# A change to a kernel

A Trainium2 kernel in raw Bass. Each change is traced through the code before it is run; then its result is given, and at the end why.

## The inputs

The reference program's inputs, by name, type and shape:

~~~text
x: float32 [1250, 512]
src: int32 [20000]
dst: int32 [20000]
edge_attr_4: float32 [20000, 4]
edge_attr_8: float32 [20000, 8]
L0_gnn_Wq: float32 [512, 512]
L0_gnn_Wk: float32 [512, 512]
L0_gnn_Wv: float32 [512, 512]
L0_gnn_Wo: float32 [512, 512]
L0_gnn_ln1_g: float32 [512]
L0_gnn_ln1_b: float32 [512]
L0_gnn_ln2_g: float32 [512]
L0_gnn_ln2_b: float32 [512]
L0_gnn_W1: float32 [512, 256]
L0_gnn_b1: float32 [256]
L0_gnn_W2: float32 [256, 512]
L0_gnn_b2: float32 [512]
L0_ffn_gate_w: float32 [8, 512]
L0_ffn_gate_b: float32 [8]
L0_ffn_w1: float32 [8, 512, 2048]
L0_ffn_b1: float32 [8, 2048]
L0_ffn_w2: float32 [8, 2048, 512]
L0_ffn_b2: float32 [8, 512]
L1_gnn_W_up0: float32 [128, 128]
L1_gnn_W_up1: float32 [128, 128]
L1_gnn_W_mlp1: float32 [8, 64]
L1_gnn_W_mlp2: float32 [64, 64]
L1_gnn_W_mlp3: float32 [64, 64]
L1_gnn_W_mlp4: float32 [64, 512]
L1_gnn_W_out0: float32 [256, 128]
L1_gnn_W_out1: float32 [256, 128]
L1_ffn_Wr_sp: float32 [512, 8]
L1_ffn_br_sp: float32 [8]
L1_ffn_Wr_fq: float32 [512, 8]
L1_ffn_br_fq: float32 [8]
L1_ffn_Ws1: float32 [512, 256]
L1_ffn_bs1: float32 [256]
L1_ffn_Ws2: float32 [256, 512]
L1_ffn_bs2: float32 [512]
L1_ffn_W1_sp: float32 [8, 512, 256]
L1_ffn_b1_sp: float32 [8, 256]
L1_ffn_W2_sp: float32 [8, 256, 512]
L1_ffn_b2_sp: float32 [8, 512]
L1_ffn_W1_fq: float32 [8, 512, 256]
L1_ffn_b1_fq: float32 [8, 256]
L1_ffn_W2_fq: float32 [8, 256, 512]
L1_ffn_b2_fq: float32 [8, 512]
~~~

## The kernel

This version passes the check below. Parts that the changes do not touch are left out, as marked.

~~~python
import math
from contextlib import ExitStack
import concourse.bass as bass
from concourse import mybir
F32 = mybir.dt.float32
F16 = mybir.dt.float16
F32R = mybir.dt.float32r
I32 = mybir.dt.int32
U32 = mybir.dt.uint32
ALU = mybir.AluOpType
ACT = mybir.ActivationFunctionType
X_AXIS = mybir.AxisListType.X
NODES, DIM, EDGES = 1250, 512, 20000
P = 125
# ... lines 15 to 22 stand in the diff
SLOTS = GROUPS * GROUP
REC = 16
EPS = 1e-5
CHUNKS = [(0, 512), (512, 512), (1024, NODES - 1024)]
EXPERTS = 8
CAP0 = int(1.2 * NODES / EXPERTS)
ROWS0 = CAP0 + 1
HALF0 = ROWS0 // 2
HID0 = 2048
MC0 = HID0 // 128
FF1 = 256
TT1 = (NODES + EXPERTS * (LANES - 1)) // LANES
# ... lines 35 to 38 left out
MUL = 128
class Chain:
    def __init__(self, engine, done):
        self.engine, self.done, self.n = engine, done, 0
    def __call__(self, instruction):
        instruction.then_inc(self.done, 1)
        self.n += 1
        self.engine.wait_ge(self.done, self.n)
def gnn_moe_gnn_moe(nc, I, out):
# ... lines 48 to 52 left out
    def tile_in(stack):
        return lambda name, shape, dt=F32: stack.enter_context(nc.sbuf_tensor(fresh(name), shape, dt))
    def bank_in(stack):
        return lambda name, shape, dt=F32: stack.enter_context(nc.psum_tensor(fresh(name), shape, dt))
    finished = []
    def sems_in(stack):
        def allocate(*names):
            handles = [nc.alloc_semaphore(name=fresh(n)) for n in names]
            stack.callback(finished.extend, handles)
            return handles
        return allocate
# ... lines 64 to 71 left out
    rec_dram = dram("rec_dram", (SLOTS, REC))
    q_dram = dram("q_dram", (DK, HEADS, NODES))
    up_dram = dram("up_dram", (NODES, DIM))
    xin0 = dram("xin0", (EXPERTS * ROWS0 + 2 * NODES, DIM))
    yout0 = dram("yout0", (EXPERTS * ROWS0, DIM))
    xin1 = {b: dram("xin1_" + b, (ROWS1, DIM)) for b in BANKS}
    yout1 = {b: dram("yout1_" + b, (ROWS1, DIM)) for b in BANKS}
    with top:
        sb = tile_in(top)
        X = sb("X", [P, TILES, DIM])
        ident = sb("ident", [128, 128])
        ones = sb("ones", [128, 128])
        before = sb("before", [128, 128])
        earlier = sb("earlier", [128, 128])
        zeros = sb("zeros", [128, DIM])
# ... lines 87 to 190 stand in the diff
                stats_done, root_done, steps, params, applied = sems_in(st)(
                    "ln_stats", "ln_root", "ln_steps", "ln_params", "ln_applied")
                stats = sb("stats", [P, TILES, 6])
                mv = sb("mv", [P, TILES, 2])
                root, rstd = sb("root", [P, TILES]), sb("rstd", [P, TILES])
                if gain is not None:
                    gainB, shiftB = sb("gainB", [P, DIM]), sb("shiftB", [P, DIM])
                pe_part, act_part = turning(st, dst, turned_to, chunks, applied) if turned_to is not None else (None, None)
                with nc.Block() as block:
                    if pool_work is not None:
                        block.gpsimd(pool_work)
# ... lines 202 to 205 left out
                        def _(sp):
                            sp.dma_start(gainB[:], row(gain).broadcast_to([P, DIM])).then_inc(params, 16)
                            sp.dma_start(shiftB[:], row(shift).broadcast_to([P, DIM])).then_inc(params, 16)
                    @block.vector
                    def _(dve):
# ... lines 211 to 216 left out
                        aggr.then_inc(stats_done, 1)
                        dve.wait_ge(root_done, 1)
                        step(nc.vector.reciprocal(rstd[:], root[:]))
                        if gain is None:
                            for t in range(TILES):
                                nc.vector.tensor_scalar(dst[:, t, :], src[:, t, :], mv[:, t, 0:1], rstd[:, t:t + 1],
                                                        ALU.subtract, ALU.mult).then_inc(applied, 1)
                        else:
                            dve.wait_ge(params, 32)
                            for t in range(TILES):
                                step(nc.vector.scalar_tensor_tensor(out=dst[:, t, :], in0=src[:, t, :], scalar=mv[:, t, 0:1],
                                                                    in1=gainB[:], op0=ALU.subtract, op1=ALU.mult))
                                nc.vector.scalar_tensor_tensor(out=dst[:, t, :], in0=dst[:, t, :], scalar=rstd[:, t:t + 1],
                                                               in1=shiftB[:], op0=ALU.mult, op1=ALU.add).then_inc(applied, 1)
                        if add_to is not None:
                            for t in range(TILES):
                                dve.wait_ge(applied, t + 1)
                                nc.vector.tensor_tensor(add_to[:, t, :], dst[:, t, :], add_to[:, t, :], ALU.add)
                    @block.scalar
                    def _(act):
                        act.wait_ge(stats_done, 1)
                        nc.scalar.activation(root[:], mv[:, :, 1], ACT.Sqrt, bias=tiny[:P, :]).then_inc(root_done, 1)
                        if act_part is not None:
                            act_part(act)
        def turning(stack, src, dst, chunks, ready=None):
            chunks = chunks or [lambda t, k=k: src[:, t, 128 * k:128 * (k + 1)] for k in range(KC)]
            ps = bank_in(stack)("ps", [128, 4, 512])
            turned, moved = sems_in(stack)("turned", "moved")
            n = len(chunks)
            def pe_part(pe):
                for t in range(TILES):
                    if ready is not None:
                        pe.wait_ge(ready, t + 1)
                    if t >= 4:
                        pe.wait_ge(moved, t - 3)
                    for k in range(n):
                        last = nc.tensor.transpose(ps[:, t % 4, P * k:P * (k + 1)], chunks[k](t), ident[:P, :P])
                    last.then_inc(turned, 1)
            def act_part(act):
                for t in range(TILES):
                    act.wait_ge(turned, t + 1)
                    nc.scalar.activation(dst[:, :, P * t:P * (t + 1)],
                                         ps[:, t % 4, 0:n * P].rearrange("p (k c) -> p k c", k=n),
                                         ACT.Copy).then_inc(moved, 1)
            return pe_part, act_part
        def transpose_all(src, dst):
            with ExitStack() as st:
                pe_part, act_part = turning(st, src, dst, None)
# ... lines 265 to 372 stand in the diff
                RECS = sb("recs_in", [128, GROUPS, EPP, REC])
                loaded, cols, hot, counted, added, cleared, zeroed = sems_in(st)(
                    "recs_loaded", "cols_ready", "one_hots_ready", "counted", "counts_added", "cleared", "zeroed")
                RING = 4
                nodes16 = sb("nodes16", [128, NODES], F16)
                ohS, ohD = sb("ohS", [128, RING, NODES], F16), sb("ohD", [128, RING, P], F16)
                ps = pb("ps", [128, 2, 2048])
                with nc.Block() as block:
                    @block.sync
                    def _(sp):
                        sp.dma_start(RECS[:], rec_dram.rearrange("(g p t) w -> p g t w", p=128, t=EPP)).then_inc(loaded, 16)
                        zeros_in = fill_zeros(sp, xin0, zeroed)
                        for bank in BANKS:
                            zeros_in += fill_zeros(sp, xin1[bank], zeroed)
                        sp.wait_ge(zeroed, zeros_in)
                    @block.gpsimd
                    def _(pool):
                        nc.gpsimd.iota(nodes16[:], pattern=[[1, NODES]], base=0, channel_multiplier=0,
                                       allow_small_or_imprecise_dtypes=True).then_inc(cols, 1)
                    @block.vector
                    def _(dve):
                        def add_counts(block, g, par):
# ... lines 395 to 397 left out
                            nc.vector.tensor_tensor(acc, acc, ps[:P, par, 0:NODES], ALU.add).then_inc(added, 1)
                        nc.vector.memset(ps[:, 1, 0:NODES], 0.0).then_inc(added, 1)
                        nc.vector.memset(LA[:], 0.0).then_inc(cleared, 1)
                        dve.wait_ge(cols, 1)
                        dve.wait_ge(loaded, 16)
# ... lines 403 to 417 left out
                    def _(pe):
                        pe.sem_inc(counted, RING)
# ... lines 420 to 430 left out
            with ExitStack() as st:
                sb = tile_in(st)
                least, logs, done = sems_in(st)("counts_floored", "logs_ready", "log_steps")
# ... lines 434 to 450 left out
                    def _(act):
                        for t in range(TILES):
                            act.wait_ge(least, t + 1)
                            if t >= 2:
                                act.wait_ge(done, TILES + 1 + 2 * (t - 1))
                            nc.scalar.activation(lg[:, t % 2, :], low[:, t % 2, :], ACT.Ln).then_inc(logs, 1)
        def attend(KT, V, LA, has, A):
            with ExitStack() as st:
                sb, pb = tile_in(st), bank_in(st)
                staged = sems_in(st)("tile_staged0", "tile_staged1")
                scored, masked, shifted, probs_ready, turned, copied, valued, inverse, normed, tick = sems_in(st)(
# ... lines 462 to 627 left out
        def node_major_product(srcT, weights, k_chunks, dst, bias=None, add=None, pool_work=None):
            with ExitStack() as st:
                sb, pb = tile_in(st), bank_in(st)
                loaded, done, moved = sems_in(st)("w_loaded", "product_done", "product_moved")
# ... lines 632 to 638 left out
                    def _(sp):
                        sp.dma_start(W[:], weights.rearrange("(k p) n -> p k n", p=128)).then_inc(loaded, 16)
                        if bias is not None:
                            sp.dma_start(biasB[:], row(bias).broadcast_to([P, DIM])).then_inc(loaded, 16)
# ... lines 643 to 665 left out
        def feature_major_layer(srcT, weights, bias, dstT, m_chunks, function, sync_work=None, pool_work=None):
# ... lines 667 to 676 left out
                    def _(sp):
                        sp.dma_start(W[:], weights.rearrange("(k p) n -> p k n", p=128)).then_inc(loaded, 16)
                        sp.dma_start(braw[:], bias.rearrange("(m p) -> m p", p=128)).then_inc(loaded, 16)
                        if sync_work is not None:
                            sync_work(sp)
# ... lines 682 to 744 left out
                    def _(act):
                        if weights_are_rows:
                            act.wait_ge(turned, 1)
                            nc.scalar.activation(W[:], ps[:, 1, 0:KC * EXPERTS].rearrange("p (k e) -> p k e", k=KC),
                                                 ACT.Copy).then_inc(w_ready, 1)
                        act.wait_ge(logits_in, 1)
                        nc.scalar.activation(probs[:], lg[:], ACT.Exp).then_inc(exped, 1)
# ... lines 752 to 780 left out
                oh = sb("oh", [P, 2, TILES, EXPERTS])
                w8, tmp, routed = (sb("w8", [P, TILES, EXPERTS]), sb("tmp", [P, TILES, EXPERTS]),
                                   sb("routed", [P, TILES, EXPERTS]))
# ... lines 784 to 796 left out
                    def _(pool):
                        nc.gpsimd.iota(node[:], pattern=[[P, TILES], [NODES, 2]], base=EXPERTS * ROWS0,
                                       channel_multiplier=1).then_inc(numbered, 1)
# ... lines 800 to 893 left out
            def program(pool):
                for t in range(TILES):
                    for c in range(choices):
                        pool.indirect_dma_start(
                            out=target, out_offset=bass.IndirectOffsetOnAxis(ap=slots[:, t, c:c + 1], axis=0),
                            in_=src[:, t, :], in_offset=None).then_inc(sent, 16)
                pool.wait_ge(sent, 16 * TILES * choices)
# ... lines 901 to 1068 left out
        def combine(picks, result=None):
            with ExitStack() as st:
                sb = tile_in(st)
                RING = 4
# ... lines 1073 to 1079 left out
                        def _(sp):
                            for t in range(TILES):
                                sp.wait_ge(added, len(picks) * (t + 1))
                                sp.dma_start(result[P * t:P * (t + 1), :], X[:, t, :]).then_inc(stored, 16)
                            sp.wait_ge(stored, 16 * TILES)
                    @block.gpsimd
                    def _(pool):
                        for n, (t, source, slots, _) in enumerate(jobs):
                            if n >= RING:
                                pool.wait_ge(added, n - RING + 1)
                            pool.indirect_dma_start(
                                out=got[:, n % RING, :], out_offset=None, in_=source,
                                in_offset=bass.IndirectOffsetOnAxis(ap=slots(t), axis=0)).then_inc(arrived[n % RING], 16)
                    @block.vector
                    def _(dve):
                        for n, (t, _, _, weight) in enumerate(jobs):
                            dve.wait_ge(arrived[n % RING], 16 * (n // RING + 1))
                            if n >= 1:
                                dve.wait_ge(added, n)
                            nc.vector.scalar_tensor_tensor(out=X[:, t, :], in0=got[:, n % RING, :], scalar=weight(t),
                                                           in1=X[:, t, :], op0=ALU.mult, op1=ALU.add).then_inc(added, 1)
# ... lines 1101 to 1103 left out
                loaded, done, moved, stored = sems_in(st)("w_loaded", "mixed", "mixed_moved", "mixed_stored")
                W = sb("Wup", [128, 2, MUL])
                rows = sb("rows", [P, TILES, DIM])
# ... lines 1107 to 1109 left out
                    def _(sp):
                        sp.dma_start(W[:, 0, :], I["L1_gnn_W_up0"]).then_inc(loaded, 16)
                        sp.dma_start(W[:, 1, :], I["L1_gnn_W_up1"]).then_inc(loaded, 16)
                        for t in range(TILES):
                            sp.wait_ge(moved, t + 1)
                            sp.dma_start(up_dram[P * t:P * (t + 1), :], rows[:, t, :]).then_inc(stored, 16)
                        sp.wait_ge(stored, 16 * TILES)
# ... lines 1117 to 1127 left out
                    def _(act):
                        for t in range(TILES):
                            act.wait_ge(done, t + 1)
                            nc.scalar.activation(rows[:, t, :], ps[:P, t % 4, :], ACT.Copy,
                                                 scale=1.0 / math.sqrt(MUL)).then_inc(moved, 1)
        def messages(MSG):
            HID = 64
# ... lines 1135 to 1148 left out
                srcI = sb("srcI", [128, GROUPS, EPP], I32)
                idx = sb("idx", [128, 2, EPP], I32)
                rows = sb("rows", [128, EPP, DIM])
# ... lines 1152 to 1157 left out
                oh = sb("oh", [128, 2, 5, P])
# ... lines 1159 to 1365 left out
                loaded, turned, moved, done, added = sems_in(st)("w_loaded", "turned", "turned_moved", "mixed", "added")
# ... lines 1367 to 1371 left out
                    def _(sp):
                        sp.dma_start(W[:, 0:2, :], I["L1_gnn_W_out0"].rearrange("(k p) n -> p k n", p=128)).then_inc(loaded, 16)
                        sp.dma_start(W[:, 2:4, :], I["L1_gnn_W_out1"].rearrange("(k p) n -> p k n", p=128)).then_inc(loaded, 16)
# ... lines 1375 to 1418 left out
        def place_nodes(chosen, slots, expertI):
            with ExitStack() as st:
                sb, pb = tile_in(st), bank_in(st)
                steps, oh_ready, totals = sems_in(st)("place_steps", "one_hots_ready", "totals_ready")
                wide = [P, TILES, EXPERTS]
                idxF = sb("idxF", [P, TILES])
                oh, before_me = sb("oh", wide), sb("before_me", wide)
                n, grp, gI, start = (sb("n", [P, EXPERTS]), sb("grp", [P, EXPERTS]), sb("gI", [P, EXPERTS], I32),
# ... lines 1427 to 1458 left out
                    def _(pe):
                        pe.wait_ge(oh_ready, 1)
                        flat = oh[:].rearrange("p t e -> p (t e)")
                        nc.tensor.matmul(ps[:P, 0, 0:TILES * EXPERTS], before[:P, :P], flat, start=True, stop=True)
                        nc.tensor.matmul(ps[:P, 1, 0:TILES * EXPERTS], ones[:P, :P], flat, start=True, stop=True).then_inc(totals, 1)
        def experts1(expertI):
            UNITS = 4
            ITERS = TT1 // 2
            FC = FF1 // 128
            with ExitStack() as st:
                sb, pb = tile_in(st), bank_in(st)
                loaded = sems_in(st)(*[f"unit_loaded{u}" for u in range(UNITS)])
                stored = sems_in(st)(*[f"unit_stored{u}" for u in range(UNITS)])
                b_loaded, b_turned, b_ready, x_turned, x_moved, hid_done, hid_moved, y_done, y_moved, y_free, tick = sems_in(st)(
# ... lines 1473 to 1482 left out
                with nc.Block() as block:
# ... lines 1484 to 1556 left out
                    def _(act):
                        act.wait_ge(b_turned, 1)
                        nc.scalar.activation(b1T[:], y_ps[:, 0, 0:2 * EXPERTS * FC].rearrange("p (e m) -> p e m", m=FC),
                                             ACT.Copy).then_inc(b_ready, 1)
                        act.wait_ge(b_ready, 1)
                        with act.Fori(0, ITERS) as r:
                            for s in range(UNITS + 1):
                                if s < UNITS:
                                    n = UNITS * r + s
                                    act.wait_ge(x_turned, n + 1)
                                    if s >= 2:
                                        act.wait_ge(hid_done, n - 1)
                                    nc.scalar.activation(xT[:, s % 2, :, :], turn_ps[:, s % 2, :].rearrange("p (k n) -> p k n", k=KC),
                                                         ACT.Copy).then_inc(x_moved, 1)
                                if s >= 1:
# ... lines 1572 to 1577 left out
                                    for m in range(FC):
                                        nc.scalar.activation(hid[:, u % 2, m, :], hid_ps[:, u % 2, 128 * m:128 * (m + 1)], ACT.Gelu,
                                                             bias=b1T[:, bass.ds(e + EXPERTS * (u % 2), 1), m:m + 1].rearrange("p a b -> p (a b)")
                                                             ).then_inc(hid_moved, 1)
                    @block.vector
                    def _(dve):
                        dve.sem_inc(y_free, UNITS)
                        with dve.Fori(0, ITERS) as r:
                            for u in range(UNITS):
                                dve.wait_ge(y_done, UNITS * r + u + 1)
                                dve.wait_ge(y_free, UNITS * r + u + 1)
                                nc.vector.tensor_tensor(ye[u][:], y_ps[:, u % 2, :], b2B[u][:], ALU.add).then_inc(y_moved, 1)
        whole_x = I["x"].rearrange("(t p) d -> p t d", p=P)
        with ExitStack() as outer:
            A = tile_in(outer)("A", [P, TILES, DIM])
# ... lines 1593 to 1606 stand in the diff
            with ExitStack() as post:
                sb1 = tile_in(post)
                (x_loaded,) = sems_in(post)("x_loaded")
                def reload_x(sp):
                    sp.dma_start(X[:], whole_x).then_inc(x_loaded, 16)
                    sp.wait_ge(x_loaded, 16)
                T, R, hT = sb1("T", [128, KC, NODES]), sb1("R", [P, TILES, DIM]), sb1("hT", [128, 2, NODES])
                transpose_all(A, T)
                node_major_product(T, I["L0_gnn_Wo"], KC, R, add=X)
                layer_norm(R, R, I["L0_gnn_ln1_g"], I["L0_gnn_ln1_b"], turned_to=T)
                feature_major_layer(T, I["L0_gnn_W1"], I["L0_gnn_b1"], hT, 2, ACT.Relu, sync_work=reload_x)
                node_major_product(hT, I["L0_gnn_W2"], 2, R, bias=I["L0_gnn_b2"], add=R)
                layer_norm(R, R, I["L0_gnn_ln2_g"], I["L0_gnn_ln2_b"], add_to=X)
        recycle()
        with ExitStack() as moe:
# ... lines 1622 to 1626 left out
            with ExitStack() as routing:
                sb2 = tile_in(routing)
# ... lines 1629 to 1636 left out
        with ExitStack() as graph:
            sb1 = tile_in(graph)
            with ExitStack() as up:
                sb2 = tile_in(up)
# ... lines 1641 to 1646 left out
        with ExitStack() as ffn:
# ... lines 1648 to 1653 left out
            with ExitStack() as routing:
                sb2 = tile_in(routing)
# ... lines 1656 to 1689 left out
~~~

## The check

Each version is built for the chip and then run in the instruction-level simulator with its race detector on. The run must end, and the outputs must be finite and agree with the reference within bounds. A version can fail by a data race, a semaphore race, a deadlock, NaN or inf, wrong values, a read of memory that it has not written, or a refusal by the build. The simulator fills memory that was never written with NaN and refuses most reads of bytes that still belong to an earlier tile.

## Change 1, to the kernel above

~~~diff
--- before.py
+++ after.py
@@ -15,8 +15,12 @@
 TILES = NODES // P
 KC = DIM // 128
 HEADS, DK = 8, 64
-ECOLS = EDGES // P
 LANES, EPP = 128, 4
+EMAIN = EDGES // LANES
+ETAIL = EDGES - EMAIN * LANES
+ECOLS = EMAIN + 1
+FILLS = 4
+BATCH = 16
 GROUP = LANES * EPP
 GROUPS = (EDGES + TILES * (GROUP - 1)) // GROUP
 GROUPS += GROUPS % 2
@@ -87,104 +91,228 @@
         count = sb("count", [128, 64])
         tiny = sb("tiny", [128, 1])
         blockI = sb("blockI", [P, GROUPS + 1], I32)
-        def order_edges(pos, recs):
+        def front(KT, V):
             with ExitStack() as st:
                 sb, pb = tile_in(st), bank_in(st)
-                loaded, consts, routed, rows_ready, totals, filled, fill_ready = sems_in(st)(
-                    "edges_loaded", "consts_ready", "routed", "rows_ready", "totals_ready", "rec_filled", "fill_ready")
-                srcI, dstI = sb("srcI", [P, ECOLS], I32), sb("dstI", [P, ECOLS], I32)
-                a4, a8 = sb("a4", [P, ECOLS, 4]), sb("a8", [P, ECOLS, 8])
-                dstF = sb("dstF", [P, ECOLS])
-                ge = sb("ge", [P, TILES + 1, ECOLS])
-                oh = sb("oh", [P, TILES, ECOLS])
-                cum = sb("cum", [P, TILES, ECOLS])
-                blk = sb("blk", [P, ECOLS])
-                onesE = sb("onesE", [P, ECOLS])
-                base, grp, gI, start = (sb("base", [P, TILES]), sb("grp", [P, TILES]),
-                                        sb("gI", [P, TILES], I32), sb("start", [P, TILES]))
-                rows = sb("rows", [P, TILES])
-                posF = sb("posF", [P, ECOLS])
+                dst_in, src_in, attr_in, x_in = sems_in(st)("dst_in", "src_in", "attr_in", "x_in")
+                w_in = sems_in(st)("wq_in", "wk_in", "wv_in")
+                consts, blanked, fill_ready, filled = sems_in(st)("consts_ready", "tails_blank", "fill_ready", "rec_filled")
+                routed, rows_ready, totals, recs_ready, pos_ready = sems_in(st)(
+                    "routed", "rows_ready", "totals_ready", "recs_ready", "positions_ready")
+                scattered = sems_in(st)("recs_scattered0", "recs_scattered1")
+                stats_done, root_done, applied, turned, turned_moved = sems_in(st)(
+                    "ln_stats", "ln_root", "ln_applied", "x_turned", "turned_moved")
+                done, moved, upper_moved, v_moved = sems_in(st)(
+                    "product_done", "product_moved", "upper_moved", "values_moved")
+                q_stored = sems_in(st)("queries_stored0", "queries_stored1")
+                srcI, dstI = sb("srcI", [LANES, ECOLS], I32), sb("dstI", [LANES, ECOLS], I32)
+                a4, a8 = sb("a4", [LANES, ECOLS, 4]), sb("a8", [LANES, ECOLS, 8])
+                pos, recs = sb("pos", [LANES, ECOLS], I32), sb("recs", [LANES, ECOLS, REC])
+                dstF, blk, posF = sb("dstF", [LANES, ECOLS]), sb("blk", [LANES, ECOLS]), sb("posF", [LANES, ECOLS])
+                onesE = sb("onesE", [LANES, ECOLS])
+                ge = sb("ge", [LANES, TILES + 1, ECOLS])
+                oh, cum = sb("oh", [LANES, TILES, ECOLS]), sb("cum", [LANES, TILES, ECOLS])
+                rows, base, grp = sb("rows", [LANES, TILES]), sb("base", [LANES, TILES]), sb("grp", [LANES, TILES])
+                gI, start = sb("gI", [LANES, TILES], I32), sb("start", [LANES, TILES])
                 bf = sb("bf", [P, GROUPS])
-                fill = sb("fill", [128, SLOTS // 128, REC])
-                ps = pb("ps", [128, 2, 512])
+                fill = sb("fill", [LANES, SLOTS // LANES // FILLS, REC])
+                stats, mv = sb("stats", [P, TILES, 6]), sb("mv", [P, TILES, 2])
+                root, rstd = sb("root", [P, TILES]), sb("rstd", [P, TILES])
+                HT, QT = sb("HT", [128, KC, NODES]), sb("QT", [128, 2, NODES])
+                W = [sb(f"Wqkv{i}", [128, KC, DIM]) for i in range(3)]
+                ps = pb("ps", [128, 8, 512])
+                TOTALS = (6, 7)
+                jobs = [(which, j, c0, cn) for which in range(2) for j in range(KC) for c0, cn in CHUNKS]
+                jobs += [(2, t, 0, DIM) for t in range(TILES)]
+                QK = 2 * KC * len(CHUNKS)
+                def main_part(ap):
+                    return ap[0:EMAIN * LANES].rearrange("(p c) -> p c", p=LANES)
+                def main_rows(ap):
+                    return ap[0:EMAIN * LANES, :].rearrange("(p c) f -> p c f", p=LANES)
                 with nc.Block() as block:
                     @block.sync
                     def _(sp):
-                        sp.dma_start(srcI[:], I["src"].rearrange("(p c) -> p c", p=P)).then_inc(loaded, 16)
-                        sp.dma_start(dstI[:], I["dst"].rearrange("(p c) -> p c", p=P)).then_inc(loaded, 16)
-                        sp.dma_start(a4[:], I["edge_attr_4"].rearrange("(p c) f -> p c f", p=P)).then_inc(loaded, 16)
-                        sp.dma_start(a8[:], I["edge_attr_8"].rearrange("(p c) f -> p c f", p=P)).then_inc(loaded, 16)
-                        sp.dma_start(X[:], I["x"].rearrange("(t p) d -> p t d", p=P)).then_inc(loaded, 16)
+                        sp.dma_start(dstI[:, 0:EMAIN], main_part(I["dst"])).then_inc(dst_in, 16)
+                        sp.wait_ge(blanked, 1)
+                        sp.dma_start(dstI[0:ETAIL, EMAIN:], I["dst"][EMAIN * LANES:].rearrange("(p c) -> p c", c=1)).then_inc(dst_in, 16)
+                        sp.dma_start(srcI[:, 0:EMAIN], main_part(I["src"])).then_inc(src_in, 16)
+                        sp.dma_start(srcI[0:ETAIL, EMAIN:], I["src"][EMAIN * LANES:].rearrange("(p c) -> p c", c=1)).then_inc(src_in, 16)
                         sp.wait_ge(fill_ready, 1)
-                        sp.dma_start(rec_dram.rearrange("(p c) w -> p c w", p=128), fill[:]).then_inc(filled, 16)
-                        sp.wait_ge(loaded, 80)
-                        sp.wait_ge(filled, 16)
+                        whole = rec_dram.rearrange("(p c) w -> p c w", p=LANES)
+                        part = SLOTS // LANES // FILLS
+                        for f in range(FILLS):
+                            sp.dma_start(whole[:, part * f:part * (f + 1), :], fill[:]).then_inc(filled, 16)
+                        for tile, name in ((a4, "edge_attr_4"), (a8, "edge_attr_8")):
+                            sp.dma_start(tile[:, 0:EMAIN, :], main_rows(I[name])).then_inc(attr_in, 16)
+                            sp.dma_start(tile[0:ETAIL, EMAIN, :], I[name][EMAIN * LANES:, :]).then_inc(attr_in, 16)
+                        x_rows = I["x"].rearrange("(t p) d -> p t d", p=P)
+                        sp.dma_start(X[0:120], x_rows[0:120]).then_inc(x_in, 16)
+                        sp.dma_start(X[120:P], x_rows[120:P]).then_inc(x_in, 16)
+                        for i, name in enumerate(("L0_gnn_Wq", "L0_gnn_Wk", "L0_gnn_Wv")):
+                            sp.dma_start(W[i][:], I[name].rearrange("(k p) n -> p k n", p=128)).then_inc(w_in[i], 16)
+                        for j in range(KC):
+                            sp.wait_ge(moved, (j + 1) * len(CHUNKS))
+                            for half in range(2):
+                                sp.dma_start(q_dram[:, 2 * j + half, :], QT[DK * half:DK * (half + 1), j % 2, :]).then_inc(q_stored[j % 2], 16)
+                        for b in range(2):
+                            sp.wait_ge(q_stored[b], 16 * KC)
                     @block.gpsimd
                     def _(pool):
+                        nc.gpsimd.memset(srcI[:, EMAIN:], 0)
+                        nc.gpsimd.memset(dstI[:, EMAIN:], -1)
+                        nc.gpsimd.memset(a4[:, EMAIN, :], 0.0)
+                        nc.gpsimd.memset(a8[:, EMAIN, :], 0.0).then_inc(blanked, 1)
                         nc.gpsimd.memset(ident[:], 0.0)
                         nc.gpsimd.memset(before[:], 0.0)
                         nc.gpsimd.memset(earlier[:], 0.0)
                         nc.gpsimd.memset(ones[:], 1.0)
-                        nc.gpsimd.memset(zeros[:], 0.0)
+                        nc.gpsimd.memset(onesE[:], 1.0)
                         nc.gpsimd.memset(tiny[:], EPS)
-                        nc.gpsimd.memset(onesE[:], 1.0)
                         nc.gpsimd.iota(count[:], pattern=[[1, 64]], base=0, channel_multiplier=0,
-                                       allow_small_or_imprecise_dtypes=True).then_inc(consts, 1)
+                                       allow_small_or_imprecise_dtypes=True)
+                        nc.gpsimd.memset(zeros[:], 0.0).then_inc(consts, 1)
                         pool.wait_ge(consts, 1)
+                        nc.gpsimd.affine_select(out=before[:], in_=before[:], compare_op=ALU.is_ge, fill=1.0,
+                                                base=0, pattern=[[-1, 128]], channel_multiplier=1)
                         nc.gpsimd.affine_select(out=ident[:], in_=ident[:], compare_op=ALU.not_equal, fill=1.0,
-                                                base=0, pattern=[[-1, 128]], channel_multiplier=1)
-                        nc.gpsimd.affine_select(out=before[:], in_=before[:], compare_op=ALU.is_ge, fill=1.0,
                                                 base=0, pattern=[[-1, 128]], channel_multiplier=1)
                         nc.gpsimd.affine_select(out=earlier[:], in_=earlier[:], compare_op=ALU.is_ge, fill=1.0,
                                                 base=0, pattern=[[1, 128]], channel_multiplier=-1).then_inc(consts, 1)
+                        pool.wait_ge(filled, 16 * FILLS)
+                        pool.wait_ge(recs_ready, 4)
+                        pool.wait_ge(pos_ready, 1)
+                        for c in range(ECOLS):
+                            rows_of = LANES if c < EMAIN else ETAIL
+                            batch = c // BATCH
+                            if c % BATCH == 0 and batch >= 2:
+                                pool.wait_ge(scattered[batch % 2], 16 * BATCH * (batch // 2))
+                            pool.indirect_dma_start(
+                                out=rec_dram, out_offset=bass.IndirectOffsetOnAxis(ap=pos[0:rows_of, c:c + 1], axis=0),
+                                in_=recs[0:rows_of, c, :], in_offset=None).then_inc(scattered[batch % 2], 16)
+                        for b in range(2):
+                            mine = sum(1 for c in range(ECOLS) if c // BATCH % 2 == b)
+                            pool.wait_ge(scattered[b], 16 * mine)
                     @block.vector
                     def _(dve):
                         step = Chain(dve, routed)
                         step(nc.vector.memset(fill[:], 0.0))
                         nc.vector.memset(fill[:, :, 1:2], -1.0).then_inc(fill_ready, 1)
-                        dve.wait_ge(loaded, 80)
+                        nc.vector.memset(ge[:, TILES, :], 0.0)
+                        nc.vector.memset(recs[:, :, 2:4], 0.0).then_inc(recs_ready, 1)
+                        dve.wait_ge(dst_in, 32)
                         step(nc.vector.tensor_copy(dstF[:], dstI[:]))
-                        step(nc.vector.tensor_copy(recs[:, :, 0], srcI[:]))
                         for b in range(TILES):
-                            nc.vector.tensor_scalar(ge[:, b, :], dstF[:], float(P * b), None, ALU.is_ge)
-                        nc.vector.tensor_copy(recs[:, :, 4:8], a4[:])
-                        nc.vector.tensor_copy(recs[:, :, 8:16], a8[:])
-                        nc.vector.memset(recs[:, :, 2:4], 0.0)
-                        step(nc.vector.memset(ge[:, TILES, :], 0.0))
+                            last = nc.vector.tensor_scalar(ge[:, b, :], dstF[:], float(P * b), None, ALU.is_ge)
+                        step(last)
                         step(nc.vector.tensor_tensor(oh[:], ge[:, 0:TILES, :], ge[:, 1:TILES + 1, :], ALU.subtract))
+                        dve.wait_ge(consts, 1)
+                        for b in range(TILES):
+                            last = nc.vector.tensor_tensor_scan(cum[:, b, :], onesE[:], oh[:, b, :], 0.0, ALU.mult, ALU.add)
+                        step(last)
+                        nc.vector.tensor_copy(rows[:], cum[:, :, ECOLS - 1]).then_inc(rows_ready, 1)
                         step(nc.vector.tensor_reduce(blk[:], ge[:, 1:TILES, :].rearrange("p b c -> p c b"), X_AXIS, ALU.add))
                         step(nc.vector.scalar_tensor_tensor(out=recs[:, :, 1], in0=blk[:], scalar=-float(P), in1=dstF[:],
                                                             op0=ALU.mult, op1=ALU.add))
-                        dve.wait_ge(consts, 2)
-                        for b in range(TILES):
-                            scan = nc.vector.tensor_tensor_scan(cum[:, b, :], onesE[:], oh[:, b, :], 0.0, ALU.mult, ALU.add)
-                        step(scan)
-                        nc.vector.tensor_copy(rows[:], cum[:, :, ECOLS - 1]).then_inc(rows_ready, 1)
+                        dve.wait_ge(src_in, 32)
+                        nc.vector.tensor_copy(recs[:, :, 0], srcI[:]).then_inc(recs_ready, 1)
                         dve.wait_ge(totals, 1)
-                        step(nc.vector.tensor_scalar(gI[:], ps[:P, 1, 0:TILES], float(GROUP - 1), None, ALU.add))
+                        step(nc.vector.tensor_scalar(gI[:], ps[:, TOTALS[1], 0:TILES], float(GROUP - 1), None, ALU.add))
                         step(nc.vector.tensor_scalar(gI[:], gI[:], int(math.log2(GROUP)), None, ALU.arith_shift_right))
                         step(nc.vector.tensor_copy(grp[:], gI[:]))
                         step(nc.vector.tensor_tensor_scan(start[:], onesE[:, 0:TILES], grp[:], 0.0, ALU.mult, ALU.add))
                         step(nc.vector.tensor_tensor(start[:], start[:], grp[:], ALU.subtract))
                         step(nc.vector.scalar_tensor_tensor(out=base[:], in0=start[:], scalar=float(GROUP),
-                                                            in1=ps[:P, 0, 0:TILES], op0=ALU.mult, op1=ALU.add))
+                                                            in1=ps[:, TOTALS[0], 0:TILES], op0=ALU.mult, op1=ALU.add))
                         for b in range(TILES):
-                            nc.vector.scalar_tensor_tensor(out=ge[:, b, :], in0=cum[:, b, :], scalar=base[:, b:b + 1],
-                                                           in1=oh[:, b, :], op0=ALU.add, op1=ALU.mult)
-                        step(nc.vector.tensor_scalar(bf[:], count[:P, 0:GROUPS], start[:, 1:2], None, ALU.is_ge))
+                            last = nc.vector.scalar_tensor_tensor(out=ge[:, b, :], in0=cum[:, b, :], scalar=base[:, b:b + 1],
+                                                                  in1=oh[:, b, :], op0=ALU.add, op1=ALU.mult)
+                        step(last)
                         step(nc.vector.tensor_reduce(posF[:], ge[:, 0:TILES, :].rearrange("p b c -> p c b"), X_AXIS, ALU.add))
                         step(nc.vector.tensor_scalar(pos[:], posF[:], -1.0, None, ALU.add))
+                        dve.sem_inc(pos_ready, 1)
+                        dve.wait_ge(x_in, 32)
+                        for t in range(TILES):
+                            last = nc.vector.bn_stats(stats[:, t, :], X[:, t, :])
+                        step(last)
+                        for t in range(TILES):
+                            last = nc.vector.bn_aggr(mv[:, t, :], stats[:, t, :])
+                        last.then_inc(stats_done, 1)
+                        dve.wait_ge(root_done, 1)
+                        step(nc.vector.reciprocal(rstd[:], root[:]))
+                        for t in range(TILES):
+                            nc.vector.tensor_scalar(X[:, t, :], X[:, t, :], mv[:, t, 0:1], rstd[:, t:t + 1],
+                                                    ALU.subtract, ALU.mult).then_inc(applied, 1)
+                        step(nc.vector.tensor_scalar(bf[:], count[:P, 0:GROUPS], start[:P, 1:2], None, ALU.is_ge))
                         for b in range(2, TILES):
-                            step(nc.vector.scalar_tensor_tensor(out=bf[:], in0=count[:P, 0:GROUPS], scalar=start[:, b:b + 1],
+                            step(nc.vector.scalar_tensor_tensor(out=bf[:], in0=count[:P, 0:GROUPS], scalar=start[:P, b:b + 1],
                                                                 in1=bf[:], op0=ALU.is_ge, op1=ALU.add))
                         nc.vector.memset(blockI[:, 0:1], 0)
                         step(nc.vector.tensor_copy(blockI[:, 1:GROUPS + 1], bf[:]))
+                        for m in range(KC * len(CHUNKS)):
+                            n = KC * len(CHUNKS) + m
+                            _, j, c0, cn = jobs[n]
+                            dve.wait_ge(upper_moved, 2 * (m + 1))
+                            for half in range(2):
+                                mine, others = slice(DK * half, DK * (half + 1)), slice(DK * (1 - half), DK * (2 - half))
+                                last = nc.vector.tensor_tensor(KT[others, 2 * j + half, c0:c0 + cn], ps[mine, n % 8, 0:cn],
+                                                               KT[mine, 2 * j + half, c0:c0 + cn].bitcast(F32), ALU.subtract)
+                            last.then_inc(moved, 1)
                     @block.tensor
                     def _(pe):
                         pe.wait_ge(consts, 2)
                         pe.wait_ge(rows_ready, 1)
-                        nc.tensor.matmul(ps[:P, 0, 0:TILES], before[:P, :P], rows[:], start=True, stop=True)
-                        nc.tensor.matmul(ps[:P, 1, 0:TILES], ones[:P, :P], rows[:], start=True, stop=True).then_inc(totals, 1)
+                        nc.tensor.matmul(ps[:, TOTALS[0], 0:TILES], before[:], rows[:], start=True, stop=True)
+                        nc.tensor.matmul(ps[:, TOTALS[1], 0:TILES], ones[:], rows[:], start=True, stop=True).then_inc(totals, 1)
+                        for t in range(TILES):
+                            pe.wait_ge(applied, t + 1)
+                            if t >= 4:
+                                pe.wait_ge(turned_moved, t - 3)
+                            for k in range(KC):
+                                last = nc.tensor.transpose(ps[:, t % 4, P * k:P * (k + 1)], X[:, t, 128 * k:128 * (k + 1)],
+                                                           ident[:P, :P])
+                            last.then_inc(turned, 1)
+                        pe.wait_ge(turned_moved, TILES)
+                        for n, (which, j, c0, cn) in enumerate(jobs):
+                            if n in (0, QK // 2, QK):
+                                pe.wait_ge(w_in[which], 16)
+                            if n >= 8:
+                                pe.wait_ge(moved, min(n - 7, QK))
+                            if n >= QK + 8:
+                                pe.wait_ge(v_moved, n - 7 - QK)
+                            for k in range(KC):
+                                if which < 2:
+                                    last = nc.tensor.matmul(ps[:, n % 8, 0:cn], W[which][:, k, 128 * j:128 * (j + 1)],
+                                                            HT[:, k, c0:c0 + cn], start=k == 0, stop=k == KC - 1)
+                                else:
+                                    last = nc.tensor.matmul(ps[:P, n % 8, :], HT[:, k, P * j:P * (j + 1)],
+                                                            W[2][:, k, :], start=k == 0, stop=k == KC - 1)
+                            last.then_inc(done, 1)
+                    @block.scalar
+                    def _(act):
+                        act.wait_ge(attr_in, 64)
+                        nc.scalar.activation(recs[:, :, 4:8], a4[:], ACT.Copy).then_inc(recs_ready, 1)
+                        nc.scalar.activation(recs[:, :, 8:16], a8[:], ACT.Copy).then_inc(recs_ready, 1)
+                        act.wait_ge(stats_done, 1)
+                        nc.scalar.activation(root[:], mv[:, :, 1], ACT.Sqrt, bias=tiny[:P, :]).then_inc(root_done, 1)
+                        for t in range(TILES):
+                            act.wait_ge(turned, t + 1)
+                            nc.scalar.activation(HT[:, :, P * t:P * (t + 1)],
+                                                 ps[:, t % 4, 0:KC * P].rearrange("p (k c) -> p k c", k=KC),
+                                                 ACT.Copy).then_inc(turned_moved, 1)
+                        for n, (which, j, c0, cn) in enumerate(jobs):
+                            act.wait_ge(done, n + 1)
+                            if which == 0:
+                                if j >= 2 and c0 == 0:
+                                    act.wait_ge(q_stored[j % 2], 32 * (j // 2))
+                                nc.scalar.activation(QT[:, j % 2, c0:c0 + cn], ps[:, n % 8, 0:cn], ACT.Copy,
+                                                     scale=1.0 / math.sqrt(DK)).then_inc(moved, 1)
+                            elif which == 1:
+                                for half in range(2):
+                                    mine = slice(DK * half, DK * (half + 1))
+                                    nc.scalar.activation(KT[mine, 2 * j + half, c0:c0 + cn], ps[mine, n % 8, 0:cn], ACT.Copy
+                                                         ).then_inc(upper_moved, 1)
+                            else:
+                                nc.scalar.activation(V[:, j, :], ps[:P, n % 8, :], ACT.Copy).then_inc(v_moved, 1)
         def layer_norm(src, dst, gain=None, shift=None, add_to=None, turned_to=None, chunks=None, pool_work=None):
             with ExitStack() as st:
                 sb = tile_in(st)
@@ -265,108 +393,6 @@
                 with nc.Block() as block:
                     block.tensor(pe_part)
                     block.scalar(act_part)
-        def record_scatter(stack, pos, recs):
-            COLS = 4
-            staged, tick = sems_in(stack)("rec_staged", "tick")
-            scattered = sems_in(stack)("rec_scattered0", "rec_scattered1")
-            pos_st = [tile_in(stack)(f"pos_st{b}", [P, COLS], I32) for b in range(2)]
-            rec_st = [tile_in(stack)(f"rec_st{b}", [P, COLS, REC]) for b in range(2)]
-            def columns(pool, c, b, first):
-                m = 2 * c + b
-                if not first:
-                    pool.wait_ge(scattered[b], 16 * COLS * c)
-                    pool.sem_inc(tick, 1)
-                nc.gpsimd.tensor_copy(pos_st[b][:], pos[:, bass.ds(m * COLS, COLS)]).then_inc(staged, 1)
-                nc.gpsimd.tensor_copy(rec_st[b][:], recs[:, bass.ds(m * COLS, COLS), :]).then_inc(staged, 1)
-                pool.wait_ge(staged, 2 * (m + 1))
-                pool.sem_inc(tick, 1)
-                for k in range(COLS):
-                    pool.indirect_dma_start(
-                        out=rec_dram, out_offset=bass.IndirectOffsetOnAxis(ap=pos_st[b][:, k:k + 1], axis=0),
-                        in_=rec_st[b][:, k, :], in_offset=None).then_inc(scattered[b], 16)
-            def part(first, end):
-                def program(pool):
-                    start = first
-                    if start == 0:
-                        for b in range(2):
-                            columns(pool, 0, b, True)
-                        start = 1
-                    with pool.Fori(start, end) as c:
-                        for b in range(2):
-                            columns(pool, c, b, False)
-                    if end * 2 * COLS == ECOLS:
-                        for b in range(2):
-                            pool.wait_ge(scattered[b], 8 * ECOLS)
-                return program
-            return part
-        def qkv(HT, KT, V, pool_work):
-            with ExitStack() as st:
-                sb, pb = tile_in(st), bank_in(st)
-                wload, done, moved, upper_moved, v_moved, q_stored = sems_in(st)(
-                    "w_loaded", "product_done", "product_moved", "upper_moved", "values_moved", "queries_stored")
-                QT = sb("QT", [128, KC, NODES])
-                W = [sb(f"Wqkv{i}", [128, KC, DIM]) for i in range(3)]
-                ps = pb("ps", [128, 8, 512])
-                jobs = []
-                for which in range(2):
-                    for j in range(KC):
-                        for c0, cn in CHUNKS:
-                            jobs.append((which, j, c0, cn))
-                for t in range(TILES):
-                    jobs.append((2, t, 0, DIM))
-                with nc.Block() as block:
-                    @block.sync
-                    def _(sp):
-                        for i, name in enumerate(("L0_gnn_Wq", "L0_gnn_Wk", "L0_gnn_Wv")):
-                            sp.dma_start(W[i][:], I[name].rearrange("(k p) n -> p k n", p=128)).then_inc(wload, 16)
-                        for j in range(KC):
-                            sp.wait_ge(moved, (j + 1) * len(CHUNKS))
-                            for half in range(2):
-                                sp.dma_start(q_dram[:, 2 * j + half, :], QT[DK * half:DK * (half + 1), j, :]).then_inc(q_stored, 16)
-                        sp.wait_ge(q_stored, 32 * KC)
-                    block.gpsimd(pool_work)
-                    @block.tensor
-                    def _(pe):
-                        pe.wait_ge(wload, 48)
-                        for n, (which, j, c0, cn) in enumerate(jobs):
-                            if n >= 8:
-                                pe.wait_ge(moved, min(n - 7, 2 * KC * len(CHUNKS)))
-                            if n >= 2 * KC * len(CHUNKS) + 8:
-                                pe.wait_ge(v_moved, n - 7 - 2 * KC * len(CHUNKS))
-                            for k in range(KC):
-                                if which < 2:
-                                    last = nc.tensor.matmul(ps[:, n % 8, 0:cn], W[which][:, k, 128 * j:128 * (j + 1)],
-                                                            HT[:, k, c0:c0 + cn], start=k == 0, stop=k == KC - 1)
-                                else:
-                                    last = nc.tensor.matmul(ps[:P, n % 8, :], HT[:, k, P * j:P * (j + 1)],
-                                                            W[2][:, k, :], start=k == 0, stop=k == KC - 1)
-                            last.then_inc(done, 1)
-                    @block.scalar
-                    def _(act):
-                        for n, job in enumerate(jobs):
-                            act.wait_ge(done, n + 1)
-                            which, j, c0, cn = job
-                            if which == 0:
-                                nc.scalar.activation(QT[:, j, c0:c0 + cn], ps[:, n % 8, 0:cn], ACT.Copy,
-                                                     scale=1.0 / math.sqrt(DK)).then_inc(moved, 1)
-                            elif which == 1:
-                                for half in range(2):
-                                    rows = slice(DK * half, DK * (half + 1))
-                                    nc.scalar.activation(KT[rows, 2 * j + half, c0:c0 + cn], ps[rows, n % 8, 0:cn], ACT.Copy
-                                                         ).then_inc(upper_moved, 1)
-                            else:
-                                nc.scalar.activation(V[:, j, :], ps[:P, n % 8, :], ACT.Copy).then_inc(v_moved, 1)
-                    @block.vector
-                    def _(dve):
-                        for m in range(KC * len(CHUNKS)):
-                            n = KC * len(CHUNKS) + m
-                            _, j, c0, cn = jobs[n]
-                            dve.wait_ge(upper_moved, 2 * (m + 1))
-                            for half in range(2):
-                                rows, others = slice(DK * half, DK * (half + 1)), slice(DK * (1 - half), DK * (2 - half))
-                                last = nc.vector.tensor_tensor(KT[others, 2 * j + half, c0:c0 + cn], ps[rows, n % 8, 0:cn],
-                                                               KT[rows, 2 * j + half, c0:c0 + cn].bitcast(F32), ALU.subtract)
-                            last.then_inc(moved, 1)
         def count_edges(LA, has):
             with ExitStack() as st:
                 sb, pb = tile_in(st), bank_in(st)
@@ -1593,14 +1619,7 @@
             with ExitStack() as attention:
                 sb1 = tile_in(attention)
                 KT, V = sb1("KT", [128, HEADS, NODES], F32R), sb1("V", [P, TILES, DIM])
-                with ExitStack() as early:
-                    sb2 = tile_in(early)
-                    pos, recs = sb2("pos", [P, ECOLS], I32), sb2("recs", [P, ECOLS, REC])
-                    order_edges(pos, recs)
-                    records = record_scatter(early, pos, recs)
-                    HT = sb2("HT", [128, KC, NODES])
-                    layer_norm(X, X, turned_to=HT, pool_work=records(0, 3))
-                    qkv(HT, KT, V, records(3, ECOLS // 8))
+                front(KT, V)
                 LA, has = sb1("LA", [P, TILES, NODES]), sb1("has", [P, TILES])
                 count_edges(LA, has)
                 attend(KT, V, LA, has, A)
~~~

### Trace

1. The diff in order.
 - Constants: `EMAIN`=156, `ETAIL`=32, `ECOLS`=157 (was 160), `FILLS`=4, `BATCH`=16. TILES=10, GROUPS=50, SLOTS=25600.
 - `order_edges` becomes `front(KT, V)`: one block on five queues. It has edge tiles on 128 lanes, `fill` of 50 rows, `QT` of 2 slots, `ps` over 8 banks and about 29 semaphores.
 - sync: tail loads, four fills, X in two pieces, W, query stores.
 - gpsimd: tail memsets, constants, unrolled scatter.
 - vector: routing, layer norm, the subtracted half of KT (`KT[others]`).
 - tensor: totals in banks 6 and 7, transposes in banks 0-3, 34 jobs.
 - scalar: attribute copies, Sqrt, evacuations.
 - `record_scatter` and `qkv` are deleted; the call site is one `front(KT, V)`.

2. Space.
 - Held outside: X 20480, four 512-byte squares 2048, zeros 2048, count/tiny/blockI 464, A 20480, KT 40000, V 20480. Sum 106000.
 - In `front`: srcI/dstI 1256, a4 2512, a8 5024, pos 628, recs 10048, dstF/blk/posF 1884, onesE 628, ge 6908, oh/cum 12560, five small lane tiles 200, bf 200, fill 3200, stats/mv/root/rstd 400, HT 20000, QT 10000, W 24576. Sum 100024.
 - The total is 206024. The Trainium skill (SBUF) gives about 208 KiB usable, 212992 bytes. About 6900 bytes remain, and padding 40 tiles to 32 bytes costs at most 1.3 KB. PSUM is exactly 8 banks, as in the old `qkv`. It fits.

3. Tail bytes. Column 156 gets DMA data on lanes 0-31 only. Are lanes 32-127 written, and in order?
 - Pool runs `memset(srcI[:, EMAIN:], 0)`, `memset(dstI[:, EMAIN:], -1)`, then a4, then a8 with `blanked`. Each Q7 core takes its own partitions in order and completion needs all eight, so `blanked`=1 covers all four memsets.
 - sync issues only `dstI[:, 0:EMAIN]` before `sp.wait_ge(blanked, 1)`; those bytes are disjoint from the tail. Every tail DMA follows the wait.
 - The vector queue reads after `dst_in` 32 and `src_in` 32 (two DMAs each), the scalar queue after `attr_in` 64 (four DMAs). Each wait is the full total, so no partial count can meet it. The pool bytes are ordered through the DMAs behind `blanked`.

4. Values for a blank lane: dst=-1, so `ge` is 0 for every b, including b=0 (-1 ≥ 0 is false), `oh`=0 and `cum` does not grow. Its `posF`=0 gives pos=-1. Is that index ever used? For c=156, `rows_of`=32, so only real rows go out. For a real edge only its own bin is nonzero: pos = cum + base - 1, with base = start·512 plus the count in earlier lanes. `before` is 1 where p<i, and the matmul now contracts all 128 lanes. The slots are distinct.

5. Vector chain. Up to the `blockI` copy, unstepped writes are each followed by a stepped later instruction on the same queue. `ge[:, TILES, :]` is set before the stepped `dstF` copy and read in `oh` afterwards. `onesE` is read after `consts` ≥ 1; that increment now sits on the `zeros` memset, after `onesE`, `tiny` and `count`. `cum` is stepped before `rows`; `ge` is overwritten only after the stepped `blk` reduce. `gI`, `grp`, `start` and `base` are each stepped. The PSUM operand in `base` is the only one in that instruction.

6. `recs_ready`: memset of columns 2:4 gives 1, the srcI copy 1, the two scalar-queue copies 2. Pool waits for 4, the whole total, so arrival order does not matter. Column 1 has no increment of its own; its write is stepped before the srcI copy. All five writes hit disjoint columns. `pos_ready` is raised by `dve.sem_inc` after `step(...pos...)` has waited for completion, so the sequencer increment is not early.

7. Scatter ring, by hand.
 - Batches 0 and 1 issue 16 DMAs each. At c=32, batch 2, the wait is `scattered[0]` ≥ 256, all of batch 0 and nothing else issued on it. At c=64 it is 512. At c=144, batch 9, it is `scattered[1]` ≥ 1024, batches 1,3,5,7.
 - At the end: even batches hold 80 columns (1280), odd ones 64+13=77 (1232). `mine` counts the same.
 - Do 32 DMAs in flight overfill the Pool rings? 32·144 is about 4600 descriptors of 16 bytes, 74 KB a side, against 16 partitions of 16 KiB each. Room remains.
 - `filled` ≥ 64 precedes every scatter, so the fills cannot overwrite records. The four fills cover columns 0-49, 50-99, 100-149, 150-199 of `whole`.

8. Layer norm and transposes. X arrives as rows 0-119 and 120-124, `x_in` 32. `stats_done` follows the last bn_aggr; `tiny` reaches the scalar queue through a vector queue that already waited on `consts`. `applied` t+1 gates each transpose; at t=4 `turned_moved` ≥ 1 frees bank 0, at t=9 ≥ 6 frees bank 1. Good.

9. Banks 6 and 7. Jobs 6 and 7 overwrite the totals. Could the vector queue still be reading? PE first waits `turned_moved` 10, which needs `applied` 10, issued after the stepped `gI` and `base` reads. Closed.

10. Jobs: QK=24. Weight waits come at n=0, 12, 24, one semaphore each. n=8 waits moved 1; n=31 waits 24; n=32 waits `v_moved` 1 for job 24 in the same bank 0; n=33 waits 2. `moved` has two writers: the scalar queue's 12 increments precede its first `upper_moved`, which gates the vector queue's first. At m=0 the vector queue reads bank 4 after both scalar-queue reads of it are complete, so they never share it.

11. QT ring. j=2 writes slot 0 after `q_stored[0]` ≥ 32, both halves of j=0; j=3 after `q_stored[1]` ≥ 32. The j=2 stores need `moved` 9, so they cannot supply that 32. The final wait is 64 per slot, two j by two halves.

12. Is there a cycle of waits? `fill_ready` depends on nothing; `blanked` on nothing; sync then issues every load without further waits until `moved` 3. The vector queue waits on totals (PE, on `rows_ready` and `consts`) and `root_done` (the scalar queue, on attributes then stats). Pool holds back nobody after `consts`. No cycle.

13. Removed block: the `staged` copies served the dynamic loop; static slices of `pos` and `recs` replace them, with no later writer. Every load is waited on by its consumer, so nothing outlives the block.

14. Weighing: no step leaves an open fault. The riskiest new access is the totals' reuse of banks 6 and 7 by the products, closed by `pe.wait_ge(turned_moved, TILES)`. The remaining doubt is interleaved-column tracking in `recs` and the space margin. The forecast is a pass.

Verdict before the run: it passes the check (chance of passing: 85 in 100).

### Result

The version passed the check. It also gave the right result on a Trainium2 chip.

## Why change 1 passed

A near version failed with a semaphore race:

~~~text
SemaphoreRace: Pool (I-209) waits for semaphore $116 recs_scattered >= 16, which can be met by Pool (I-113) (incremented it to 16) and also by Pool (I-206) (incremented it to 512): on hardware the wait may pass after either.
~~~

From that version to this one:

~~~diff
--- before.py
+++ after.py
@@ -21,5 +21,5 @@
 ECOLS = EMAIN + 1
 FILLS = 4
-IN_FLIGHT = 32
+BATCH = 16
 GROUP = LANES * EPP
 GROUPS = (EDGES + TILES * (GROUP - 1)) // GROUP
@@ -98,10 +98,12 @@
                 w_in = sems_in(st)("wq_in", "wk_in", "wv_in")
                 consts, blanked, fill_ready, filled = sems_in(st)("consts_ready", "tails_blank", "fill_ready", "rec_filled")
-                routed, rows_ready, totals, recs_ready, pos_ready, scattered = sems_in(st)(
-                    "routed", "rows_ready", "totals_ready", "recs_ready", "positions_ready", "recs_scattered")
+                routed, rows_ready, totals, recs_ready, pos_ready = sems_in(st)(
+                    "routed", "rows_ready", "totals_ready", "recs_ready", "positions_ready")
+                scattered = sems_in(st)("recs_scattered0", "recs_scattered1")
                 stats_done, root_done, applied, turned, turned_moved = sems_in(st)(
                     "ln_stats", "ln_root", "ln_applied", "x_turned", "turned_moved")
-                done, moved, upper_moved, v_moved, q_stored = sems_in(st)(
-                    "product_done", "product_moved", "upper_moved", "values_moved", "queries_stored")
+                done, moved, upper_moved, v_moved = sems_in(st)(
+                    "product_done", "product_moved", "upper_moved", "values_moved")
+                q_stored = sems_in(st)("queries_stored0", "queries_stored1")
                 srcI, dstI = sb("srcI", [LANES, ECOLS], I32), sb("dstI", [LANES, ECOLS], I32)
                 a4, a8 = sb("a4", [LANES, ECOLS, 4]), sb("a8", [LANES, ECOLS, 8])
@@ -152,6 +154,7 @@
                             sp.wait_ge(moved, (j + 1) * len(CHUNKS))
                             for half in range(2):
-                                sp.dma_start(q_dram[:, 2 * j + half, :], QT[DK * half:DK * (half + 1), j % 2, :]).then_inc(q_stored, 16)
-                        sp.wait_ge(q_stored, 32 * KC)
+                                sp.dma_start(q_dram[:, 2 * j + half, :], QT[DK * half:DK * (half + 1), j % 2, :]).then_inc(q_stored[j % 2], 16)
+                        for b in range(2):
+                            sp.wait_ge(q_stored[b], 16 * KC)
                     @block.gpsimd
                     def _(pool):
@@ -181,10 +184,13 @@
                         for c in range(ECOLS):
                             rows_of = LANES if c < EMAIN else ETAIL
-                            if c >= IN_FLIGHT:
-                                pool.wait_ge(scattered, 16 * (c - IN_FLIGHT + 1))
+                            batch = c // BATCH
+                            if c % BATCH == 0 and batch >= 2:
+                                pool.wait_ge(scattered[batch % 2], 16 * BATCH * (batch // 2))
                             pool.indirect_dma_start(
                                 out=rec_dram, out_offset=bass.IndirectOffsetOnAxis(ap=pos[0:rows_of, c:c + 1], axis=0),
-                                in_=recs[0:rows_of, c, :], in_offset=None).then_inc(scattered, 16)
-                        pool.wait_ge(scattered, 16 * ECOLS)
+                                in_=recs[0:rows_of, c, :], in_offset=None).then_inc(scattered[batch % 2], 16)
+                        for b in range(2):
+                            mine = sum(1 for c in range(ECOLS) if c // BATCH % 2 == b)
+                            pool.wait_ge(scattered[b], 16 * mine)
                     @block.vector
                     def _(dve):
@@ -298,5 +304,5 @@
                             if which == 0:
                                 if j >= 2 and c0 == 0:
-                                    act.wait_ge(q_stored, 32 * (j - 1))
+                                    act.wait_ge(q_stored[j % 2], 32 * (j // 2))
                                 nc.scalar.activation(QT[:, j % 2, c0:c0 + cn], ps[:, n % 8, 0:cn], ACT.Copy,
                                                      scale=1.0 / math.sqrt(DK)).then_inc(moved, 1)
~~~

The place most likely to break was the flow control of the unrolled scatter. Many indirect DMAs are in flight and several share a semaphore, so a partial count can be filled by any of them.

In the near version every DMA incremented the one `scattered`, and at c=32 the queue waited `pool.wait_ge(scattered, 16 * (c - IN_FLIGHT + 1))`, which is 16. By then 32 DMAs were outstanding, worth 512. The message says just that: `recs_scattered >= 16` can be met by I-113, which brings it to 16, and also by I-206, which brings it to 512. I-113 and I-206 are likely the DMAs of c=0 and c=31.

The passing version alternates two semaphores by batch and waits only at `c % BATCH == 0`, for `16 * BATCH * (batch // 2)`. At c=32 that is 256 on `scattered[0]`, everything issued on it so far, so only completion of all of batch 0 meets it.

The deciding rule is the message's; the Trainium skill on DMA agrees that two DMAs in flight on one semaphore can fill each other's count. The query stores got the same split: `q_stored[j % 2]` with `32 * (j // 2)` is a full total when j=2 and j=3 wait.

The trace in hindsight. Step 7 decided it, noting that at c=32 the wait covers "all of batch 0 and nothing else issued on it"; step 11 did the same for `q_stored`. The totals recount: 80 and 77 columns, 1280 and 1232.

Step 2 recounts too: count 256, tiny 4 and blockI 204 make 464 together, `ones`, `before`, `earlier` and `ident` at 512 each make 2048, and the sum 106000 stands.

Step 7's ring capacity is an estimate. The pass settles the doubt about interleaved columns of `recs` in the checker, and the build accepted the space; the chip run gave right values.

To carry over. When a stream of DMAs is throttled by a semaphore, check that each wait asks for everything issued on that semaphore so far, except what is ordered after the increments it counts; any other smaller count needs its own semaphore per batch or slot.
